# A change to a kernel

A Trainium2 kernel in raw Bass. Each change is traced through the code before it is run; then its result is given, and at the end why.

## The inputs

The reference program's inputs, by name, type and shape:

~~~text
L0_attn_states: float32 [4, 1024, 128]
L0_attn_Wq: float32 [128, 1024]
L0_attn_bq: float32 [1024]
L0_attn_Wk: float32 [128, 1024]
L0_attn_bk: float32 [1024]
L0_attn_Wv: float32 [128, 1024]
L0_attn_bv: float32 [1024]
L0_attn_Wo: float32 [1024, 128]
L0_attn_bo: float32 [128]
L0_ffn_q_w: float32 [128, 128]
L0_ffn_q_b: float32 [128]
L0_ffn_k_w: float32 [128, 64]
L0_ffn_k_b: float32 [64]
L0_ffn_v_w: float32 [128, 64]
L0_ffn_v_b: float32 [64]
L0_ffn_o_w: float32 [128, 128]
L0_ffn_o_b: float32 [128]
L0_ffn_router_w: float32 [128, 8]
L0_ffn_router_b: float32 [8]
L0_ffn_w1: float32 [8, 128, 256]
L0_ffn_b1: float32 [8, 256]
L0_ffn_w2: float32 [8, 256, 128]
L0_ffn_b2: float32 [8, 128]
~~~

## The kernel

This version passes the check below. Parts that the changes do not touch are left out, as marked.

~~~python
from contextlib import ExitStack
import concourse.bass as bass
from concourse import mybir
F32 = mybir.dt.float32
F16 = mybir.dt.float16
BF16 = mybir.dt.bfloat16
U32 = mybir.dt.uint32
ALU = mybir.AluOpType
ACT = mybir.ActivationFunctionType
AX = mybir.AxisListType
P = 128
B, S, D = 4, 1024, 128
T = S // P
NT = B * T
HALF = 512
H1, DH = 16, 64
PAIRS = H1 // 2
# ... lines 18 to 20 left out
LAT = H2 * KD
GH = 4
GROUPS = H2 // GH
# ... lines 24 to 27 left out
E, F = 8, 256
FC = F // P
# ... lines 30 to 41 left out
    def __init__(self, eng, sem, per=0, turn=0):
        self.eng, self.sem, self.n, self.turn = eng, sem, 0, turn
# ... lines 44 to 55 left out
def build(nc, states, Wq, bq, Wk, bk, Wv, bv, Wo, bo, q_w, q_b, k_w, k_b, v_w, v_b, o_w, o_b,
# ... lines 57 to 62 left out
    with ExitStack() as ctx:
        def sb(name, shape, dt=F32):
            return ctx.enter_context(nc.sbuf_tensor(name, shape, dt))
        def sem(name):
            return ctx.enter_context(nc.semaphore(name))
        apart = sem("apart")
        def wait_apart(eng, semaphore, count):
            if not isinstance(count, int) or count > 0:
                eng.wait_ge(semaphore, count)
                eng.sem_inc(apart, 1)
        psum = ctx.enter_context(nc.psum_tensor("psum", [P, 8 * HALF], F32))
        def bank(n, count=1):
            return psum[:, n * HALF:(n + count) * HALF]
        X = sb("X", [P, NT, D])
        acc = sb("acc", [P, NT, D])
        hs = sb("hs", [P, NT, D])
        ident = sb("ident", [P, P])
# ... lines 80 to 101 left out
            def take(self, words, dt=F32):
                v = arena[:, self.at:self.at + words]
                self.at += words
                assert self.at <= self.end, self.at
                return v if dt == F32 else v.bitcast(dt)
# ... lines 107 to 132 left out
        with nc.Block() as block:
            @block.sync
            def _(sp):
                for b in range(B):
                    sp.dma_start(X[:, b * T:(b + 1) * T, :], x_dram[:, b * T:(b + 1) * T, :]).then_inc(x_in[b], 16)
# ... lines 138 to 147 left out
            def _(act):
# ... lines 149 to 155 left out
                for dst, src in ((bo_b, bo), (vb_b, v_b), (ob_b, o_b), (rb_b, router_b)):
                    act.dma_start(dst[:, :], src.partition_broadcast(P)).then_inc(small_in, 16)
# ... lines 158 to 163 left out
                for b in range(B):
                    act.wait_ge(xt_ps, b + 1)
                    nc.scalar.copy(xT_all[:, b, 0, :], bank(2 * b, 2)).then_inc(xt_hi, 1)
                act.wait_ge(biasT_ps, 1)
                act.wait_ge(xt_lo, 1)
                nc.scalar.copy(qk_bias, bank(0)[:, 0:2 * PAIRS].rearrange("p (t n) -> p t n", t=2)).then_inc(a0s, 1)
                nc.scalar.copy(b1T[:, :], bank(0)[:, 2 * PAIRS:2 * PAIRS + E * FC]).then_inc(a0s, 1)
                act.wait_ge(small_in, 16 * SMALL)
                for t in range(2):
                    half = slice(t * LAT, (t + 1) * LAT)
                    nc.scalar.copy(w_lat[:, half].rearrange("p (d h) -> p d h", d=KD),
                                   w_lat_in[:, half].rearrange("p (h d) -> p d h", d=KD)).then_inc(a0s, 1)
                nc.scalar.copy(acc[:, :, :], bo_b[:, :].unsqueeze(1).to_broadcast([P, NT, D])).then_inc(a0s, 1)
                act.wait_ge(a0s, 5)
            @block.gpsimd
            def _(pool):
                nc.gpsimd.memset(ident[:, :], 0.0).then_inc(consts0, 1)
# ... lines 181 to 188 left out
                nc.gpsimd.tensor_copy(identb[:, :], ident[:, :]).then_inc(consts, 1)
                pool.wait_ge(consts, 6)
                for b in range(B):
                    now = slice(b * T, (b + 1) * T)
                    pool.wait_ge(mv0, b + 1)
                    nc.gpsimd.tensor_scalar(rstd[:, now], mv[:, now, 1], EPS, None, ALU.add).then_inc(p0, 1)
# ... lines 195 to 197 left out
            def _(dve):
# ... lines 199 to 205 left out
                for b in range(B):
                    dve.wait_ge(x_in[b], 16)
                    norm_stats(dve, steps, lambda t: X[:, b * T + t, :], b).then_inc(mv0, 1)
# ... lines 209 to 218 left out
                nc.vector.scalar_tensor_tensor(
                    W_all[32:64, :, VSLOT + 2, :], vbias[32:64, :].rearrange("p (n c) -> p n c", n=PAIRS), WSCALE,
                    rows[32:64], ALU.mult, ALU.subtract).then_inc(wlo_done, 1)
# ... lines 222 to 291 left out
        with nc.Block() as block:
            @block.sync
            def _(sp):
                def load_inputs(n):
                    if not isinstance(n, int) or n > 0:
                        sp.wait_ge(qk_done, 2 * n)
                    at = bass.ds(n % PAIRS, 1)
                    sp.dma_start(xT, xT_all[:, bass.ds(n // PAIRS, 1), :, :].rearrange("p a h s -> p (a h) s")
                                 ).then_inc(xt_in, 16)
                    sp.dma_start(w_v, W_all[:, at, VSLOT:NSLOT, :].rearrange("p a j c -> p (a j) c")).then_inc(wv_in, 16)
                    sp.dma_start(w_qk, W_all[:, at, 0:VSLOT, :].rearrange("p a j c -> p (a j) c")).then_inc(wqk_in, 16)
# ... lines 303 to 313 left out
                def load_o(n):
                    upto(sp, wo_done, n)
                    sp.dma_start(w_o, Wo[bass.ds((n % PAIRS) * P, P), :]).then_inc(wo_in, 16)
# ... lines 317 to 329 left out
            def _(pe):
# ... lines 331 to 363 left out
                def context(g, par):
                    for kt, q0, n, c in CAUSAL[g]:
                        half = q0 // HALF
                        first = g == half and kt == 0
# ... lines 368 to 441 left out
            def _(act):
                def tanh(n, j, par):
# ... lines 444 to 446 left out
                    bias = qk_bias[:, j, bass.ds(n % PAIRS, 1)]
                    nc.scalar.activation(qk_hi[j], PJ, ACT.Tanh, scale=1.0 / WSCALE, bias=bias).then_inc(tanh_done, 1)
                    wait_apart(act, lo_done, 2 * (n - 1) + j + 1)
                    nc.scalar.activation(qk_f32[j], PJ, ACT.Tanh, scale=1.0 / WSCALE, bias=bias).then_inc(tanh_done, 1)
# ... lines 451 to 489 left out
            def _(pool):
# ... lines 491 to 493 left out
                def mask(i, s, g):
                    wait_apart(pool, exp_done, 10 * i + 2 * g + s + 1)
                    tiles = probs[s][g].rearrange("p (a c) -> p a c", a=2)[:, :, 0:P]
# ... lines 497 to 500 left out
                def pair(i, par, first=False, last=False):
# ... lines 502 to 504 left out
                    for s in range(2):
                        pool.wait_ge(exp_done, 10 * i + 5 + s)
                        nc.gpsimd.tensor_tensor(sum_full[s], probs[s][1], probs[s][2], ALU.add).then_inc(full_summed, 1)
# ... lines 508 to 512 left out
            def _(dve):
# ... lines 514 to 518 left out
                def add_output(n):
# ... lines 520 to 525 left out
                    nc.vector.tensor_tensor(v, PJ.rearrange("p (t c) -> p t c", t=T), v, ALU.add).then_inc(acc_added, 1)
                def normalise(n, steps):
                    for half in range(2):
                        dve.wait_ge(den_done, 2 * n + half + 1)
# ... lines 530 to 540 left out
                    nc.vector.tensor_tensor(ctxT[:, HALF:], OUT[1], rden[:, HALF:], ALU.mult).then_inc(ctx_ready, 1)
                def pair(i, par, first=False, last=False):
# ... lines 543 to 552 left out
                    for s in range(2):
                        steps.now(n0 + 1 + s)
                        v = sum_lo[s][:, 3 * P:]
                        nc.vector.tensor_tensor(v, v, probs[s][0][:, 7 * P:], ALU.add).then_inc(lo_summed, 1)
# ... lines 557 to 630 left out
        def batch(v, b):
            return v[:, b * T:(b + 1) * T, :]
        with nc.Block() as block:
            @block.vector
            def _(dve):
                steps = Steps(dve, d2)
                def moments(src, b, turn):
                    at = 2 * b + turn
                    slot = (at % B) * T
# ... lines 640 to 642 left out
                    if at >= B:
                        dve.wait_ge(rstd2, at - B + 1)
# ... lines 645 to 647 left out
                def normed(dst, src, b, turn):
                    slot = ((2 * b + turn) % B) * T
                    dve.wait_ge(rstd2, 2 * b + turn + 1)
                    for t in range(T):
                        last = nc.vector.tensor_scalar(dst[:, t, :], src[:, t, :], mv[:, slot + t, 0:1],
                                                       rstd[:, slot + t:slot + t + 1], ALU.subtract, ALU.mult)
                    return last
                def latent(b):
                    dve.wait_ge(lv_ps, b + 1)
                    nc.vector.tensor_tensor(batch(lat_vals, b), bank(6 + b % 2).rearrange("p (t c) -> p t c", t=T),
                                            wide(vb_b[:, :]), ALU.add).then_inc(lv_ready, 1)
# ... lines 659 to 668 left out
                for b in range(B + 2):
# ... lines 670 to 672 left out
                    if b == 0:
                        nc.vector.tensor_tensor(head_rows, ident[:, MAXROW:MAXROW + GH], ident[:, MAXROW + GH:MAXROW + 2 * GH],
                                                ALU.add).then_inc(init3h, 1)
                        dve.wait_ge(init3h, 1)
                        nc.vector.tensor_tensor(head_rows, head_rows, ident[:, MAXROW + 2 * GH:MAXROW + 3 * GH],
                                                ALU.add).then_inc(init3h, 1)
                    if 1 <= b <= B:
                        normed(batch(hs, b - 1), batch(X, b - 1), b - 1, 1).then_inc(hs_ready, 1)
                    if b < B:
                        normed(batch(acc, b), batch(acc, b), b, 0).then_inc(normed2, 1)
# ... lines 683 to 690 left out
            def _(pool):
                def inverse_deviation(b, turn):
                    at = 2 * b + turn
                    now = slice((at % B) * T, (at % B + 1) * T)
                    pool.wait_ge(stats2, at + 1)
                    if at >= B:
                        pool.wait_ge(normed2 if turn == 0 else hs_ready, (at - B) // 2 + 1)
                    nc.gpsimd.tensor_scalar(rstd[:, now], mv[:, now, 1], EPS, None, ALU.add).then_inc(pow2, 1)
                    pool.wait_ge(pow2, at + 1)
                    nc.gpsimd.tensor_tensor(rstd[:, now], rstd[:, now], mhalf[:, now], ALU.pow).then_inc(rstd2, 1)
                def keys(b):
# ... lines 702 to 706 left out
                    nc.gpsimd.tensor_tensor(kpm[:, HALF:], k[:, 0:HALF], k[:, HALF:], ALU.subtract).then_inc(kpm_ready, 1)
# ... lines 708 to 717 left out
                for b in range(B + 2):
# ... lines 719 to 722 left out
                    if b < B:
                        pool.wait_ge(normed2, b + 1)
                        nc.gpsimd.tensor_tensor(batch(X, b), batch(X, b), batch(acc, b), ALU.add).then_inc(x_added, 1)
                        inverse_deviation(b, 1)
                        pool.wait_ge(x_added, b + 1)
                        nc.gpsimd.tensor_copy(batch(acc, b), wide(ob_b[:, :])).then_inc(acc_set, 1)
# ... lines 729 to 737 left out
            def _(act):
                for b in range(B):
                    nc.scalar.activation(batch(acc, b), batch(acc, b), ACT.Tanh).then_inc(tanh2, 1)
# ... lines 741 to 753 left out
                def queries_keys(b):
# ... lines 755 to 758 left out
                    nc.scalar.copy(hsT[m], bank(2 * m, 2)).then_inc(hsT_ready, 1)
# ... lines 760 to 764 left out
                    nc.scalar.activation(qk[m], bank(4, 2), ACT.Identity, bias=b_lat[:, 0:1]).then_inc(qk_ready, 1)
                    nc.scalar.activation(qk_part[m][0], bank(4, 2), ACT.Identity, bias=b_lat[:, 0:1]
                                         ).then_inc(part_ready[0], 1)
                def parts(b):
                    m = b % 2
                    act.wait_ge(kpm_ready, b + 1)
                    nc.scalar.copy(kpm_part[m][0], kpm).then_inc(kpm_part_ready[0], 1)
                    act.wait_ge(rest_ready, b + 1)
                    nc.scalar.copy(qk_part[m][1], qk_rest).then_inc(part_ready[1], 1)
                    act.wait_ge(kpm_rest_ready, b + 1)
                    nc.scalar.copy(kpm_part[m][1], kpm_rest).then_inc(kpm_part_ready[1], 1)
# ... lines 776 to 848 left out
        def unit(n, u):
            m = AHEAD + 2 * u
            return n + m // UNITS, m % UNITS
        def batch_tiles(v, n, first, count):
            if isinstance(n, int):
                at = (n // GROUPS) * T + first
                return v[:, at:at + count, :]
            return v[:, bass.ds((n // GROUPS) * T + first, count), :]
        with nc.Block() as block:
            @block.sync
            def _(sp):
# ... lines 860 to 867 left out
                def load_ow(n, par):
                    at = (n % GROUPS) * GH * KD
# ... lines 870 to 894 left out
            def _(pool):
                def take_values(n, par):
                    at = (n % GROUPS) * GH * KD
# ... lines 898 to 911 left out
                for k, parts in enumerate((w1_parts, w2_parts)):
                    pool.wait_ge(experts_got, 16 * (k + 1))
                    nc.gpsimd.tensor_scalar(experts_in, experts_in, WSCALE, None, ALU.mult).then_inc(w_split, 1)
# ... lines 915 to 924 left out
            def _(pe):
                def scores(n, par, u, j):
                    half, kt, at = u // T, u % T, GH * u + j
# ... lines 928 to 931 left out
                def values(n, par, u):
                    half, kt = u // T, u % T
# ... lines 934 to 942 left out
                def maxima(par, m, slot):
                    qt, j = m // GH, m % GH
                    k = kpm_rows[par] if m % 2 else k_rows[par]
                    for h in range(2):
                        last = nc.tensor.matmul(slot[:, h * HALF:(h + 1) * HALF], q_rows[par][:, j, qt * P:(qt + 1) * P],
                                                k[:, j, h * HALF:(h + 1) * HALF], start=True, stop=True)
# ... lines 949 to 963 left out
                def group(n, par, first=False, last=False):
                    for u in range(STEPS3):
                        if u % T == 0:
                            pe.wait_ge(tops_ready, 2 * n + u // T + 1)
                        g, m = unit(0, u)
                        units = not (last and g)
                        before = UNITS * n + AHEAD + 2 * u
                        if g and m == 0 and not last:
                            pe.wait_ge(qk_in[1 - par], 16 * QK_DMAS * ((n + 1) // 2 + 1))
                            if not first:
# ... lines 974 to 976 left out
                        def products():
                            if u > 0:
                                values(n, par, u - 1)
                            elif not first:
# ... lines 981 to 983 left out
                        if u == PROJECT1 + 1 and not first:
                            pe.wait_ge(proj3_added, 2 * n)
                        elif u == TURN1 + 1:
                            pe.wait_ge(topT_read, 2 * n + 2)
                        elif u == PROJECT0 + 1:
                            pe.wait_ge(proj3_added, 2 * n + 1)
                        elif u == TURN0 + 1 and not last:
                            pe.wait_ge(topT_read, 2 * n + 3)
                        elif units:
# ... lines 993 to 999 left out
                        if u == PROJECT1 and not first:
# ... lines 1001 to 1018 left out
                group(0, 0, first=True)
                group(1, 1)
                with pe.Fori(1, N2 // 2 - 1) as k:
# ... lines 1022 to 1028 left out
            def _(act):
                def difference_sizes(n, m, slot):
                    act.wait_ge(mx_done, UNITS * n + m + 1)
                    nc.scalar.activation(gap, slot[:, HALF:], ACT.Abs).then_inc(gap_ready, 1)
                def exp(n, u, j):
                    act.wait_ge(t_done, 64 * n + 4 * u + j + 1)
                    if j == 0:
                        if not isinstance(n, int) or n > 0 or u >= 2:
# ... lines 1037 to 1039 left out
                def top_rows_out(n, par, h):
                    act.wait_ge(topT_done, 2 * n + h + 1)
                    nc.scalar.copy(q_rows[par][MAXROW:MAXROW + PARTS * GH, 0, h * HALF:(h + 1) * HALF],
                                   TOPT.bitcast(BF16)[MAXROW:MAXROW + PARTS * GH, 0:HALF]).then_inc(topT_read, 1)
                def group(n, par, last=False):
                    for u in range(STEPS3):
# ... lines 1046 to 1052 left out
                        g, m = unit(0, u)
# ... lines 1054 to 1060 left out
                with act.Fori(1, N2 // 2 - 1) as k:
# ... lines 1062 to 1066 left out
            def _(dve):
                def maxima(n, m, slot):
                    if m in (0, UNITS // 2):
                        if not isinstance(n, int) or n > 0:
                            dve.wait_ge(parts_ready, 2 * n - 1 + (m > 0))
                    if m % 2 == 1:
                        wait_apart(dve, gap_ready, (UNITS * n + m + 1) // 2)
                        nc.vector.tensor_tensor_reduce(
                            out=gap, in0=slot[:, 0:HALF], in1=gap, scale=0.5, scalar=LOWEST, op0=ALU.add, op1=ALU.max,
                            accum_out=tops[:, m:m + 1]).then_inc(top_done, 1)
                    else:
                        dve.wait_ge(mx_done, UNITS * n + m + 1)
                        nc.vector.tensor_reduce(tops[:, m:m + 1], slot, AX.X, ALU.max).then_inc(top_done, 1)
# ... lines 1080 to 1083 left out
                def top_part0(n, h, steps):
                    dve.wait_ge(top_done, UNITS * n + 16 * (h + 1))
                    if not isinstance(n, int) or n > 0:
                        dve.wait_ge(topT_done, 2 * n - 1 + h)
                    steps.done(nc.vector.tensor_scalar(half_part(0, h), half_tops(tops, h), -1.0, None, ALU.mult))
                def top_left(h, steps):
                    steps.now()
                    steps.done(nc.vector.scalar_tensor_tensor(half_tops(top_rest, h), half_tops(tops, h), -1.0,
                                                              half_part(0, h), ALU.mult, ALU.subtract))
# ... lines 1093 to 1099 left out
                def spread_tops(n, par, h):
                    dve.wait_ge(topT_read, 2 * n + h + 1)
                    rows = q_rows[par][MAXROW:MAXROW + PARTS * GH, :, h * HALF:(h + 1) * HALF]
                    nc.vector.tensor_copy(rows[:, 1:, :], rows[:, 0:1, :].to_broadcast([PARTS * GH, GH - 1, HALF])
# ... lines 1104 to 1110 left out
                def normalise(n, h, steps):
                    steps.now()
                    if not isinstance(n, int) or n > 0 or h > 0:
                        dve.wait_ge(proj3_done, 2 * n + h)
                    steps.done(nc.vector.tensor_tensor(
                        out_norm.rearrange("p (b r) -> p b r", r=32)[:, :, 0:KD],
                        outT.rearrange("p (b r) -> p b r", r=32)[:, :, 0:KD],
                        out_rden.unsqueeze(2).to_broadcast([P, HALF // 32, KD]), ALU.mult))
# ... lines 1119 to 1121 left out
                def add(n, h):
                    dve.wait_ge(proj3_done, 2 * n + h + 1)
                    upto(dve, proj3_added, 2 * n + h)
                    v = batch_tiles(acc, n, 4 * h, 4)
                    nc.vector.tensor_tensor(v, PO.rearrange("p (t c) -> p t c", t=4), v, ALU.add).then_inc(proj3_added, 1)
                def group(n, par, first=False, last=False):
                    steps = Steps(dve, d3, D3, n)
                    if not first:
                        steps.base = steps.base - 2
                    for u in range(STEPS3):
                        g, m = unit(0, u)
# ... lines 1133 to 1147 left out
                        if u == 0 and not first:
                            read_outputs(n - 1, 1)
                        if u == 1 and not first:
                            normalise(n - 1, 1, steps)
                        if u == PROJECT1 and not first:
                            add(n - 1, 1)
# ... lines 1154 to 1157 left out
                        if u == PROJECT0:
                            add(n, 0)
# ... lines 1160 to 1169 left out
                        if u == 0 and not first:
                            invert(n - 1, 1, steps)
                        if u == 1 and not first:
# ... lines 1173 to 1177 left out
                    assert steps.n == D3 - 2 * first - 3 * last, steps.n
# ... lines 1179 to 1184 left out
                        top_part1(0, start)
                        top_part2(0, start)
                spread_tops(0, 0, 0)
                group(0, 0, first=True)
                group(1, 1)
                with dve.Fori(1, N2 // 2 - 1) as k:
                    for par in range(2):
                        group(2 * k + par, par)
                group(N2 - 2, 0)
                group(N2 - 1, 1, last=True)
                read_outputs(N2 - 1, 1)
                end = Steps(dve, d3s, 3, 1)
                invert(N2 - 1, 1, end)
                normalise(N2 - 1, 1, end)
# ... lines 1199 to 1206 stand in the diff
        sorted8 = a4.take(NT * E).rearrange("p (t e) -> p t e", t=NT)
        index8 = a4.take(NT * E, U32).rearrange("p (t e) -> p t e", t=NT)
        index_f = a4.take(NT * 2).rearrange("p (t k) -> p t k", t=NT)
        picked = a4.take(NT * E).rearrange("p (t e) -> p t e", t=NT)
        row_top, row_sum, row_rcp = (a4.take(NT) for _ in range(3))
        shift = a4.take(NT)
        w1_e = [a4.take(F, F16).rearrange("p (h f) -> p h f", h=2) for _ in range(2)]
        w2_e = [a4.take(FC * D, F16).rearrange("p (h c d) -> p h c d", h=2, c=FC) for _ in range(2)]
# ... lines 1215 to 1224 stand in the diff
        w1_ready = [sem(f"w1_ready{m}") for m in range(2)]
# ... lines 1226 to 1237 stand in the diff
        with nc.Block() as block:
            @block.sync
            def _(sp):
                def load(e, par):
                    sp.dma_start(w1_e[par], w1_parts[:, bass.ds(e, 1), :, :].rearrange("p a h f -> p (a h) f")
                                 ).then_inc(w1_ready[par], 16)
                    sp.dma_start(w2_e[par].rearrange("p h c d -> p h (c d)"),
                                 w2_parts[:, bass.ds(e, 1), :, :].rearrange("p a h f -> p (a h) f")
# ... lines 1246 to 1274 stand in the diff
                    n = B * e + b
                    if b == 0:
                        pe.wait_ge(w1_ready[par], 16 * (e // 2 + 1))
# ... lines 1278 to 1284 stand in the diff
                            passes = ((0, 0), (0, 1), (1, 0))
                            for m, (w, x) in enumerate(passes):
                                last = nc.tensor.matmul(HP[c][:, half * HALF:(half + 1) * HALF],
                                                        w1_e[par][:, w, c * P:(c + 1) * P], mT[:, x, tok],
                                                        start=(m == 0), stop=(m == 2))
                        last.then_inc(h_done, 1)
                def output(n, par, slot):
# ... lines 1292 to 1297 stand in the diff
                    for t in range(T):
                        tok = slice(t * P, (t + 1) * P)
                        for c in range(FC):
                            passes = ((act_hi, 0), (act_hi, 1), (act_lo, 0))
                            for m, (h, w) in enumerate(passes):
# ... lines 1303 to 1348 stand in the diff
                output(N4 - 1, 1, 1)
            @block.scalar
# ... lines 1351 to 1361 stand in the diff
                        if c == 0 and (not isinstance(n, int) or n >= 2):
                            act.wait_ge(y_done, n - 1)
                        wait_apart(act, h_done, FC * n + c + 1)
                        at = FC * e + c
                        bias = b1T[:, at:at + 1] if isinstance(e, int) else b1T[:, bass.ds(at, 1)]
# ... lines 1367 to 1405 stand in the diff
                    nc.gpsimd.tensor_scalar(shift[:, now], mv[:, now, 0], -1.0, None, ALU.mult).then_inc(pow5, 1)
                    nc.gpsimd.tensor_scalar(rstd[:, now], mv[:, now, 1], EPS, None, ALU.add).then_inc(pow5, 1)
                    pool.wait_ge(pow5, 2 * b + 2)
# ... lines 1409 to 1414 stand in the diff
                def step(ins):
                    steps.done(ins)
# ... lines 1417 to 1427 stand in the diff
                        dve.wait_ge(gelu_done, FC * n + c + 1)
                        nc.vector.tensor_tensor(act_lo[slot][c], act_f32[slot][c], act_hi[slot][c], ALU.subtract
                                                ).then_inc(act_split, 1)
# ... lines 1431 to 1437 stand in the diff
                        last = nc.vector.scalar_tensor_tensor(hs[:, t, :], YP[b % 2][:, (t % T) * P:(t % T + 1) * P], c,
# ... lines 1439 to 1456 stand in the diff
                step(nc.vector.tensor_tensor(logits, logits, over_e(row_rcp), ALU.mult))
# ... lines 1458 to 1468 stand in the diff
                    step(nc.vector.tensor_tensor(dst, wide(iota_e[:, :], NT), over_e(index_f[:, :, k]), ALU.is_equal))
                    step(nc.vector.tensor_tensor(dst, dst, over_e(sorted8[:, :, k]), ALU.mult))
# ... lines 1471 to 1500 stand in the diff
                        add(e, b)
                for b in range(B):
                    if b < B - 1:
                        low_act(N4 - B + b + 1, (b + 1) % 2)
                    add(E - 1, b)
                    dve.wait_ge(y_added, N4 - B + b + 1)
                    for t in range(b * T, (b + 1) * T):
                        steps.done(nc.vector.bn_stats(stats[:, t, :], hs[:, t, :]))
                    steps.now()
# ... lines 1510 to 1517 stand in the diff
        "L0_ffn_v_b", "L0_ffn_o_w", "L0_ffn_o_b", "L0_ffn_router_w", "L0_ffn_router_b", "L0_ffn_w1", "L0_ffn_b1",
        "L0_ffn_w2", "L0_ffn_b2"]
def kernel(**inputs):
    import numpy as np
    from concourse import bacc
    from concourse.bass_utils import run_bass_kernel_spmd
    nc = bacc.Bacc("TRN2", target_bir_lowering=False, num_devices=1)
    arrays, args = {}, []
    for name in _INS:
        a = np.ascontiguousarray(inputs[name])
        arrays[f"in_{name}"] = a
        args.append(nc.dram_tensor(f"in_{name}", a.shape, mybir.dt.from_np(a.dtype), kind="ExternalInput").ap())
    out = nc.dram_tensor("out_x", (B, S, D), F32, kind="ExternalOutput").ap()
    build(nc, *args, out)
    r = run_bass_kernel_spmd(nc, [arrays], core_ids=[0])
    return r.results[0]["out_x"]
~~~

## The check

Each version is built for the chip and then run in the instruction-level simulator with its race detector on. The run must end, and the outputs must be finite and agree with the reference within bounds. A version can fail by a data race, a semaphore race, a deadlock, NaN or inf, wrong values, a read of memory that it has not written, or a refusal by the build. The simulator fills memory that was never written with NaN and refuses most reads of bytes that still belong to an earlier tile.

## Change 1, to the kernel above

~~~diff
--- before.py
+++ after.py
@@ -1199,8 +1199,9 @@
                 turn_outputs(end)
                 add(N2 - 1, 1)
         a4 = Arena()
+        TC = P // E
         mT = a4.take(B * S, F16).rearrange("p (h t) -> p h t", h=2)
-        mT_b = [a4.take(S) for _ in range(2)]
+        mT_b = [a4.take(S) for _ in range(B)]
         cw = a4.take(E * NT).rearrange("p (e t) -> p e t", e=E)
         c_tok = a4.take(NT * E).rearrange("p (t e) -> p t e", t=NT)
         logits = a4.take(NT * E).rearrange("p (t e) -> p t e", t=NT)
@@ -1215,10 +1216,12 @@
         act_f32 = [[a4.take(S) for _ in range(FC)] for _ in range(2)]
         act_hi = [[a4.take(S // 2, F16) for _ in range(FC)] for _ in range(2)]
         act_lo = [[a4.take(S // 2, F16) for _ in range(FC)] for _ in range(2)]
-        c_rows = a4.take(S)
-        b2_pad = a4.take(D)
+        cT = a4.take(2 * P)
+        b2_diag = a4.take(TC * D).rearrange("p (t d) -> p t d", t=TC)
         HP = [bank(0, 2), bank(2, 2)]
         YP = [bank(4, 2), bank(6, 2)]
+        LOGITS = [bank(n)[:, 0:T * E] for n in (4, 6, 5, 7)]
+        TURNED = [*YP, *HP]
         mT_ps, mT_ready, mhi_ready, mlo_ready = sem("mT_ps"), sem("mT_ready"), sem("mhi_ready"), sem("mlo_ready")
         lg_ps, lg_ready, exp4, cen4, d4, cw_ready = (sem("lg_ps"), sem("lg_ready"), sem("exp4"), sem("cen4"), sem("d4"),
                                                      sem("cw_ready"))
@@ -1226,12 +1229,13 @@
         w2_ready = [sem(f"w2_ready{m}") for m in range(2)]
         h_done, gelu_done, y_done, y_added = sem("h_done"), sem("gelu_done"), sem("y_done"), sem("y_added")
         act_split = sem("act_split")
-        cT_ps, cT_ready, b2_done, b2_added, pad4 = sem("cT_ps"), sem("cT_ready"), sem("b2_done"), sem("b2_added"), sem("pad4")
+        diag_clear, cT_ps, cT_ready, b2_done, b2_added = (sem("diag_clear"), sem("cT_ps"), sem("cT_ready"), sem("b2_done"),
+                                                          sem("b2_added"))
         stats5, pow5, rstd5, normed5, out_ready, d5 = (sem("stats5"), sem("pow5"), sem("rstd5"), sem("normed5"),
                                                        sem("out_ready"), sem("d5"))
         dve_normed5, b2_in, stored = sem("dve_normed5"), sem("b2_in"), sem("stored")
+        last_out_ready = sem("last_out_ready")
         N4 = E * B
-        BIASES_AT = 2 * B - 1
         HT = T // 2
         def over_e(col):
             return col.unsqueeze(2).to_broadcast([P, NT, E])
@@ -1246,29 +1250,32 @@
                                  ).then_inc(w2_ready[par], 16)
                 for e in range(2):
                     load(e, e)
-                sp.wait_ge(pad4, 2)
-                sp.dma_start(b2_pad[0:E, :], b2).then_inc(b2_in, 16)
+                sp.wait_ge(diag_clear, 1)
+                for t in range(TC):
+                    sp.dma_start(b2_diag[t * E:(t + 1) * E, t, :], b2).then_inc(b2_in, 16)
                 with sp.Fori(1, E // 2) as k:
                     for par in range(2):
                         sp.wait_ge(y_done, B * (2 * k + par - 1))
                         load(2 * k + par, par)
                 for b in range(B):
                     now = slice(b * T, (b + 1) * T)
-                    sp.wait_ge(out_ready, b + 1)
+                    if b < B - 1:
+                        sp.wait_ge(out_ready, b + 1)
+                    else:
+                        sp.wait_ge(last_out_ready, 1)
                     sp.dma_start(out_dram[:, now, :], X[:, now, :]).then_inc(stored, 16)
                 sp.wait_ge(stored, 16 * B)
             @block.tensor
             def _(pe):
                 def turn_inputs(b):
-                    if b >= 2:
-                        pe.wait_ge(lg_ready, b - 1)
                     for t in range(T):
-                        last = nc.tensor.transpose(YP[b % 2][:, t * P:(t + 1) * P], acc[:, b * T + t, :], ident[:, :])
+                        last = nc.tensor.transpose(TURNED[b][:, t * P:(t + 1) * P], acc[:, b * T + t, :], ident[:, :])
                     last.then_inc(mT_ps, 1)
                 def route(b):
-                    pe.wait_ge(mhi_ready, b + 1)
+                    pe.wait_ge(mT_ready, b + 1)
+                    pe.wait_ge(mhi_ready, b % 2 + 1)
                     for t in range(T):
-                        last = nc.tensor.matmul(YP[b % 2][:, t * E:(t + 1) * E], mT_b[b % 2][:, t * P:(t + 1) * P],
+                        last = nc.tensor.matmul(LOGITS[b][:, t * E:(t + 1) * E], mT_b[b][:, t * P:(t + 1) * P],
                                                 w_router[:, :], start=True, stop=True, skip_group_check=True)
                     last.then_inc(lg_ps, 1)
                 def hidden(e, par, b, first):
@@ -1278,7 +1285,11 @@
                     if isinstance(e, int) and e == 0:
                         pe.wait_ge(mlo_ready, b + 1)
                     for c in range(FC):
-                        if not first:
+                        if first:
+                            pe.wait_ge(mhi_ready, c + 3)
+                        elif c == 0 and isinstance(n, int) and n == B:
+                            pe.wait_ge(cT_ready, 1)
+                        else:
                             pe.wait_ge(gelu_done, FC * (n - 1) + c + 1)
                         for half in range(2):
                             tok = slice(b * S + half * HALF, b * S + (half + 1) * HALF)
@@ -1292,6 +1303,8 @@
                     pe.wait_ge(act_split, FC * (n + 1))
                     if isinstance(n, int) and n < 2:
                         pe.wait_ge(lg_ready, n + 3)
+                    elif isinstance(n, int) and B <= n < 2 * B - 1:
+                        pe.wait_ge(b2_added, n - B + 1)
                     else:
                         pe.wait_ge(y_added, n - 1)
                     pe.wait_ge(w2_ready[par], 16 * (n // (2 * B) + 1))
@@ -1303,46 +1316,44 @@
                                 last = nc.tensor.matmul(YP[slot][:, tok], h[slot][c][:, tok], w2_e[par][:, w, c, :],
                                                         start=(c == 0 and m == 0), stop=(c == FC - 1 and m == 2))
                     last.then_inc(y_done, 1)
-                def biases():
-                    pe.wait_ge(b2_in, 16)
-                    for b in range(B):
-                        slot = YP[(b + 1) % 2]
-                        if b < 2:
-                            pe.wait_ge(y_added, BIASES_AT + b - 1)
-                        else:
-                            pe.wait_ge(b2_added, b - 1)
-                        if b == 0:
-                            pe.wait_ge(cw_ready, 1)
-                        for t in range(T):
-                            last = nc.tensor.transpose(slot[0:E, t * P:(t + 1) * P], c_tok[:, b * T + t, :], ident[:, :])
-                        last.then_inc(cT_ps, 1)
-                        pe.wait_ge(cT_ready, b + 1)
-                        for t in range(T):
-                            last = nc.tensor.matmul(slot[:, t * P:(t + 1) * P], c_rows[:, t * P:(t + 1) * P], b2_pad,
-                                                    start=True, stop=True)
-                        last.then_inc(b2_done, 1)
-                    pe.wait_ge(b2_added, B)
-                def expert(e, par):
+                def turn_weights():
+                    pe.wait_ge(cw_ready, 1)
+                    pe.wait_ge(gelu_done, FC * B - 1)
+                    for k in range(2):
+                        last = nc.tensor.transpose(HP[0][:, k * P:(k + 1) * P],
+                                                   c_tok[:, k * TC:(k + 1) * TC, :].rearrange("p t e -> p (t e)"), ident[:, :])
+                    last.then_inc(cT_ps, 1)
+                def bias(b):
+                    pe.wait_ge(y_added, B + b - 1)
+                    if b == 0:
+                        pe.wait_ge(b2_in, 16 * TC)
+                    k, at = b * T // TC, b * T % TC
+                    for half in range(2):
+                        first = at + half * T // 2
+                        last = nc.tensor.matmul(YP[b % 2][:, half * HALF:(half + 1) * HALF], cT[:, k * P:(k + 1) * P],
+                                                b2_diag[:, first:first + T // 2, :].rearrange("p t d -> p (t d)"),
+                                                start=True, stop=True)
+                    last.then_inc(b2_done, 1)
+                def expert(e, par, biases=False):
                     for b in range(B):
                         hidden(e, par, b, False)
                         output(B * e + b - 1, par if b > 0 else 1 - par, (b - 1) % 2)
-                turn_inputs(0)
-                turn_inputs(1)
-                route(0)
+                        if biases:
+                            bias(b)
+                for b in range(B):
+                    turn_inputs(b)
+                for b in range(B):
+                    route(b)
                 hidden(0, 0, 0, True)
-                turn_inputs(2)
-                route(1)
                 hidden(0, 0, 1, False)
-                turn_inputs(3)
-                route(2)
-                route(3)
                 output(0, 0, 0)
                 hidden(0, 0, 2, False)
                 output(1, 0, 1)
                 hidden(0, 0, 3, False)
+                turn_weights()
                 output(2, 0, 0)
-                expert(1, 1)
-                biases()
+                expert(1, 1, biases=True)
+                pe.wait_ge(b2_added, B)
                 with pe.Fori(1, E // 2) as k:
                     for par in range(2):
                         expert(2 * k + par, par)
@@ -1351,11 +1362,9 @@
             def _(act):
                 def inputs(b):
                     act.wait_ge(mT_ps, b + 1)
-                    if b >= 2:
-                        act.wait_ge(lg_ps, b - 1)
-                        act.wait_ge(mlo_ready, b - 1)
-                    nc.scalar.copy(mT_b[b % 2], YP[b % 2]).then_inc(mT_ready, 1)
-                    nc.scalar.copy(mT[:, 0, b * S:(b + 1) * S], YP[b % 2]).then_inc(mhi_ready, 1)
+                    nc.scalar.copy(mT_b[b], TURNED[b]).then_inc(mT_ready, 1)
+                def inputs_hi(b):
+                    nc.scalar.copy(mT[:, 0, b * S:(b + 1) * S], TURNED[b]).then_inc(mhi_ready, 1)
                 def unit(e, b):
                     n = B * e + b
                     for c in range(FC):
@@ -1367,39 +1376,40 @@
                         nc.scalar.activation(act_hi[b % 2][c], HP[c], ACT.Gelu, scale=1.0 / WSCALE, bias=bias)
                         nc.scalar.activation(act_f32[b % 2][c], HP[c], ACT.Gelu, scale=1.0 / WSCALE, bias=bias
                                              ).then_inc(gelu_done, 1)
-                def normed(b):
+                def normed(b, tiles):
                     act.wait_ge(rstd5, 2 * b + 2)
-                    for t in range(b * T, b * T + HT):
+                    for t in range(b * T, b * T + tiles):
                         last = nc.scalar.activation(hs[:, t, :], hs[:, t, :], ACT.Identity, scale=rstd[:, t:t + 1],
                                                     bias=shift[:, t:t + 1])
                     last.then_inc(normed5, 1)
                 inputs(0)
+                inputs_hi(0)
                 inputs(1)
-                unit(0, 0)
+                inputs_hi(1)
                 inputs(2)
-                unit(0, 1)
                 inputs(3)
+                inputs_hi(2)
+                inputs_hi(3)
                 act.wait_ge(cen4, 1)
                 nc.scalar.activation(logits, logits, ACT.Exp).then_inc(exp4, 1)
-                unit(0, 2)
-                unit(0, 3)
-                for b in range(B):
-                    unit(1, b)
-                for b in range(B):
-                    act.wait_ge(cT_ps, b + 1)
-                    act.wait_ge(pad4, 2)
-                    if b > 0:
-                        act.wait_ge(b2_done, b)
-                    nc.scalar.copy(c_rows[0:E, :], YP[(b + 1) % 2][0:E, :]).then_inc(cT_ready, 1)
+                for e in range(2):
+                    for b in range(B):
+                        unit(e, b)
+                    if e == 0:
+                        act.wait_ge(cT_ps, 1)
+                        nc.scalar.copy(cT, HP[0][:, 0:2 * P]).then_inc(cT_ready, 1)
                 with act.Fori(2, E) as e:
                     for b in range(B):
                         unit(e, b)
-                for b in range(B):
-                    normed(b)
+                for b in range(B - 1):
+                    normed(b, T)
+                normed(B - 1, HT)
             @block.gpsimd
             def _(pool):
-                nc.gpsimd.memset(c_rows, 0.0).then_inc(pad4, 1)
-                nc.gpsimd.memset(b2_pad, 0.0).then_inc(pad4, 1)
+                nc.gpsimd.memset(b2_diag, 0.0).then_inc(diag_clear, 1)
+                def residual(b):
+                    pool.wait_ge(normed5, b + 1)
+                    nc.gpsimd.tensor_tensor(batch(X, b), batch(X, b), batch(hs, b), ALU.add).then_inc(out_ready, 1)
                 for b in range(B):
                     now = slice(b * T, (b + 1) * T)
                     pool.wait_ge(stats5, b + 1)
@@ -1409,6 +1419,8 @@
                     nc.gpsimd.tensor_tensor(rstd[:, now], rstd[:, now], mhalf[:, now], ALU.pow).then_inc(rstd5, 1)
                     pool.wait_ge(rstd5, 2 * b + 1)
                     nc.gpsimd.tensor_tensor(shift[:, now], shift[:, now], rstd[:, now], ALU.mult).then_inc(rstd5, 1)
+                    if b > 0:
+                        residual(b - 1)
             @block.vector
             def _(dve):
                 steps = Steps(dve, d4)
@@ -1417,11 +1429,11 @@
                     steps.now()
                 def low(b):
                     dve.wait_ge(mhi_ready, b + 1)
-                    nc.vector.tensor_tensor(mT[:, 1, b * S:(b + 1) * S], mT_b[b % 2], mT[:, 0, b * S:(b + 1) * S],
+                    nc.vector.tensor_tensor(mT[:, 1, b * S:(b + 1) * S], mT_b[b], mT[:, 0, b * S:(b + 1) * S],
                                             ALU.subtract).then_inc(mlo_ready, 1)
                 def take_logits(b):
                     dve.wait_ge(lg_ps, b + 1)
-                    nc.vector.tensor_tensor(batch(logits, b), YP[b % 2][:, 0:T * E].rearrange("p (t e) -> p t e", t=T),
+                    nc.vector.tensor_tensor(batch(logits, b), LOGITS[b].rearrange("p (t e) -> p t e", t=T),
                                             wide(rb_b[:, :]), ALU.add).then_inc(lg_ready, 1)
                 def low_act(n, slot):
                     for c in range(FC):
@@ -1431,7 +1443,9 @@
                 def add(e, b):
                     n = B * e + b
                     dve.wait_ge(y_done, n + 1)
-                    if not isinstance(n, int) or n >= B:
+                    if isinstance(e, int) and e == 1:
+                        dve.wait_ge(b2_added, b + 1)
+                    elif not isinstance(n, int) or n >= B:
                         dve.wait_ge(y_added, n - B + 1)
                     for t in range(b * T, (b + 1) * T):
                         c = cw[:, e, t:t + 1] if isinstance(e, int) else cw[:, bass.ds(e, 1), t]
@@ -1439,18 +1453,16 @@
                                                               hs[:, t, :], ALU.mult, ALU.add)
                     last.then_inc(y_added, 1)
                 low(0)
+                take_logits(0)
                 low(1)
-                take_logits(0)
-                low(2)
                 take_logits(1)
-                low(3)
                 take_logits(2)
                 take_logits(3)
-                low_act(0, 0)
-                low_act(1, 1)
                 dve.wait_ge(lg_ready, B)
                 step(nc.vector.tensor_reduce(row_top, logits, AX.X, ALU.max))
                 nc.vector.tensor_tensor(logits, logits, over_e(row_top), ALU.subtract).then_inc(cen4, 1)
+                low(2)
+                low(3)
                 dve.wait_ge(exp4, 1)
                 step(nc.vector.tensor_reduce(row_sum, logits, AX.X, ALU.add))
                 step(nc.vector.reciprocal(row_rcp, row_sum))
@@ -1458,11 +1470,12 @@
                 for t in range(NT):
                     steps.done(nc.vector.max(sorted8[:, t, :], logits[:, t, :]))
                 steps.now()
+                low_act(0, 0)
                 for t in range(NT):
                     steps.done(nc.vector.max_index(index8[:, t, :], sorted8[:, t, :], logits[:, t, :]))
                 steps.now()
+                low_act(1, 1)
                 step(nc.vector.tensor_copy(index_f, index8[:, :, 0:2]))
-                low_act(2, 0)
                 step(nc.vector.scalar_tensor_tensor(row_sum, sorted8[:, :, 0], 1e-8, sorted8[:, :, 1], ALU.add, ALU.add))
                 step(nc.vector.reciprocal(row_rcp, row_sum))
                 for k, dst in ((0, c_tok), (1, picked)):
@@ -1471,30 +1484,30 @@
                 step(nc.vector.tensor_tensor(c_tok, c_tok, picked, ALU.add))
                 step(nc.vector.tensor_scalar(row_rcp, row_rcp, 0.3, None, ALU.mult))
                 nc.vector.tensor_tensor(c_tok, c_tok, over_e(row_rcp), ALU.mult).then_inc(cw_ready, 1)
+                low_act(2, 0)
                 dve.wait_ge(cw_ready, 1)
                 step(nc.vector.tensor_scalar(cw.rearrange("p e t -> p t e"), c_tok, 1.0 / WSCALE, None, ALU.mult))
+                def add_bias(b):
+                    dve.wait_ge(b2_done, b + 1)
+                    dve.wait_ge(y_added, b + 1)
+                    v = batch(hs, b)
+                    nc.vector.tensor_tensor(v, YP[b % 2].rearrange("p (t d) -> p t d", t=T), v, ALU.add).then_inc(b2_added, 1)
                 def finish(b):
                     dve.wait_ge(rstd5, 2 * b + 1)
                     for t in range(b * T + HT, (b + 1) * T):
                         last = nc.vector.tensor_scalar(hs[:, t, :], hs[:, t, :], mv[:, t, 0:1], rstd[:, t:t + 1],
                                                        ALU.subtract, ALU.mult)
                     last.then_inc(dve_normed5, 1)
-                    dve.wait_ge(dve_normed5, b + 1)
+                    dve.wait_ge(dve_normed5, 1)
                     dve.wait_ge(normed5, b + 1)
-                    nc.vector.tensor_tensor(batch(X, b), batch(X, b), batch(hs, b), ALU.add).then_inc(out_ready, 1)
+                    nc.vector.tensor_tensor(batch(X, b), batch(X, b), batch(hs, b), ALU.add).then_inc(last_out_ready, 1)
                 for e in range(2):
                     for b in range(B):
-                        if e == 1 and b == B - 1:
-                            for k in range(B):
-                                dve.wait_ge(b2_done, k + 1)
-                                dve.wait_ge(y_added, BIASES_AT)
-                                v = batch(hs, k)
-                                nc.vector.tensor_tensor(v, YP[(k + 1) % 2].rearrange("p (t d) -> p t d", t=T), v, ALU.add
-                                                        ).then_inc(b2_added, 1)
-                            dve.wait_ge(b2_added, B)
                         if B * e + b > 1:
                             low_act(B * e + b + 1, (b + 1) % 2)
                         add(e, b)
+                        if B * e + b in range(B - 1, 2 * B - 1):
+                            add_bias(B * e + b - (B - 1))
                 with dve.Fori(2, E - 1) as e:
                     for b in range(B):
                         low_act(B * e + b + 1, (b + 1) % 2)
@@ -1510,8 +1523,6 @@
                     for t in range(b * T, (b + 1) * T):
                         last = nc.vector.bn_aggr(mv[:, t, :], stats[:, t, :])
                     last.then_inc(stats5, 1)
-                    if b > 0:
-                        finish(b - 1)
                 finish(B - 1)
 _INS = ["L0_attn_states", "L0_attn_Wq", "L0_attn_bq", "L0_attn_Wk", "L0_attn_bk", "L0_attn_Wv", "L0_attn_bv",
         "L0_attn_Wo", "L0_attn_bo", "L0_ffn_q_w", "L0_ffn_q_b", "L0_ffn_k_w", "L0_ffn_k_b", "L0_ffn_v_w",
~~~

### Trace

1. Hunks in order.
- Arena: `TC = P // E` = 16; `mT_b` grows from 2 to 4 buffers.
- `c_rows`, `b2_pad` become `cT` [P, 256] and `b2_diag` [P, 16, 128]. `LOGITS` names banks 4, 6, 5, 7; `TURNED` is YP0, YP1, HP0, HP1 (banks 4-5, 6-7, 0-1, 2-3).
- Semaphores: `pad4` goes; `diag_clear` and `last_out_ready` come; `BIASES_AT` goes.
- Sync: 16 DMAs of `b2` into `b2_diag`; the last store waits on `last_out_ready`.
- PE: inputs, routing, `hidden` and `output` waits; `biases` becomes `turn_weights` and `bias`.
- ACT: `inputs` split in two, `cT` copy, `normed(b, tiles)`.
- Pool: new memset, `residual` adds.
- DVE: order of `low`/`low_act`, new `add_bias`, `finish` only for the last batch.

2. Space. Words: mT 4096, mT_b 4096, six tables of 256 (1536), small 192, weights 1024, act_f32 4096, act_hi and act_lo 4096, cT and b2_diag 2304. That makes 21440 words, 85760 bytes; growth is 3200 words. `assert self.at <= self.end` guards it, but the arena's size is left out, so no total can be formed.

3. Turning inputs. PE writes `TURNED[0..3]` without a wait: four disjoint bank pairs, first use in this block. ACT runs `inputs(0)`, hi(0), inputs(1), hi(1), inputs(2), inputs(3), hi(2), hi(3), each input on `mT_ps` >= b+1. No buffer is reused, so the removed `lg_ready`, `lg_ps` and `mlo_ready` waits have nothing left to guard: `mT_b[b]` has one writer and one generation.

4. Can `route` overwrite a bank ACT still reads? Route 0 writes bank 4 after `mT_ready` 1 and `mhi_ready` 1, so both reads of YP0 are over. Route 1 writes bank 6 after `mhi_ready` 2. Route 2 writes bank 5, again YP0; `b % 2 + 1` = 1 and `mT_ready` 3 supplies `mT_b[2]`. Route 3 writes bank 7 after `mhi_ready` 2 and `mT_ready` 4. DVE reads each logits set in a bank of its own, so `take_logits(0)` on bank 4 does not meet route 2 on bank 5. The Trainium skill's page on PSUM makes any two engines in one bank and quadrant at once an error; no such pair appears here.

5. First `hidden`. HP0 is still input 2 and HP1 input 3. `pe.wait_ge(mhi_ready, c + 3)` asks 3 for c=0 and 4 for c=1; hi(2) is the third increment and hi(3) the fourth, and the copies to `mT_b` come earlier on the same ACT queue, which the skill calls strict FIFO. The `mlo_ready` 1 wait is met by `low(0)`, which waits only on `mhi_ready` 1.

6. Does the start deadlock? DVE: low(0), take_logits(0), low(1), take_logits 1 to 3, max, `cen4`, low(2), low(3), then `exp4`. ACT reaches `cen4` after all inputs, with no dependence on low(2). PE's hidden(1) needs `mlo_ready` 2 and `gelu_done` 1; ACT gives the latter after Exp. `output(0)` needs `act_split` 2 from `low_act(0, 0)`, placed after the maxima, with `lg_ready` 3 covering logits 0 and 2 in YP0. `output(1)` needs `lg_ready` 4, covering banks 6 and 7. hidden(2) needs `mlo_ready` 3, given before `exp4`. The chain moves.

7. `turn_weights`. It waits `cw_ready` 1 and `gelu_done` 7. Unit 3, c=0 is increment 2*3+1 = 7, so HP0 has been read; ACT may still read HP1, banks 2-3, while PE writes bank 0. Unit(0,3) needs `y_done` 2, and `output(1)` precedes hidden(3) on PE. DVE gives `cw_ready` before `low_act(2, 0)`, needing only gelu 4 for `low_act(1, 1)`. ACT then takes `cT_ps` 1 after unit(0,3) and copies 256 columns. hidden n=4, c=0 waits `cT_ready` 1, so HP0 is free; c=1 waits `gelu_done` 8.

8. Are the bias values right? `c_tok[:, k*16:(k+1)*16, :]` is 16*8 = 128 columns, transposed so row t*8+e of `cT` holds tile k*16+t, expert e. `b2_diag[t*E:(t+1)*E, t, :]` holds `b2` on the diagonal and zeros elsewhere, so the product for column block t is the sum over e. For b=0..3, k = 0,0,1,1 and at = 0,8,0,8; `half * T // 2` is 0 or 4, giving 512 columns, one bank. Zeros come from the Pool memset before `diag_clear`, which SP awaits; PE awaits `16 * TC` = 256, the total of all sixteen DMAs, so no partial count stands for completion.

9. YP through expert 1, by hand.
- output(3) into YP1 waits `y_added` 2 (add 1 read YP1). bias(0) into YP0 waits `y_added` 3 (add 2 read it).
- DVE: low_act(4), add(0,3), add_bias(0) gives `b2_added` 1. output(4) into YP0 waits exactly 1.
- bias(1) into YP1 waits `y_added` 4. add_bias(1) gives 2; output(5) waits 2.
- bias(2) waits `y_added` 5, output(6) waits `b2_added` 3, bias(3) waits `y_added` 6.
- output(7) is in the loop, n a register, so it asks only `y_added` 6, which does not cover add_bias(3) on YP1. The PE wait `b2_added` B before the loop does.

10. Is there a cycle here? low_act(4) needs unit(1,0), so hidden(4), hence `cT_ready`, and `y_done` 3, hence output(2), whose `y_added` 1 and `act_split` 6 precede on DVE. add_bias(0) blocks DVE until bias(0), which needs output(3) with `act_split` 8, already given by low_act(3), and `y_added` 3. Next: low_act(5) needs hidden(5), after bias(0) on PE, and `y_done` 4. For the last, low_act(7) needs hidden(7) and `y_done` 6; add(1,2) needs output(6); bias(3) follows; PE's wait for 4 is met. low_act(8) and output(7) then come from the loop's first trip.

11. `hs` order. add_bias(b) waits `y_added` b+1, the add of expert 0 to that batch; add(1,b) waits `b2_added` b+1; add(2,b) waits `y_added` n-3, which is add(1,b). The read-modify-writes are chained.

12. The tail. ACT normalises batches 0 to 2 whole after `rstd5` 2b+2; Pool's residual(b-1) comes after it has issued batch b's rstd5 pair and waits `normed5` b, so no cycle forms. Batch 3 is split: ACT takes four tiles, DVE four; `finish(3)` waits `dve_normed5` 1 (its single increment) and `normed5` 4. `out_ready` comes from Pool alone, reaching 3; `last_out_ready` from DVE alone. No counter has two incrementing engines. Operands are all SBUF on Pool, as its lack of PSUM access requires.

13. DVE reordering. The `low_act` calls sit after `steps.now()` or a `step`, and touch only act buffers. act_lo[0] for unit 2 is written after gelu 5, which ACT issues only after `y_done` 1. Sound.

14. Weighing. No fault is met. The riskiest new access is output(7) over bias(3) in YP1, closed by `pe.wait_ge(b2_added, B)`. What remains open is the unseen arena size. The forecast is a pass.

Verdict before the run: it passes the check (chance of passing: 88 in 100).

### Result

The version passed the check.

## Why change 1 passed

A near version was refused by the build:

~~~text
ValueError: I-10329: Engine Pool is invalid for TensorScalarPtr instruction. Must be DVE. A scalar_tensor_tensor runs only on the Vector engine (DVE), and the compiler refuses the program. Use nc.vector.scalar_tensor_tensor
  line 1515, in kernel: build(nc, *args, out)
  line 1370, in build: @block.gpsimd
  line 1382, in _: last = nc.gpsimd.scalar_tensor_tensor(
~~~

From that version to this one (the hunks that bear on the fault; 11 others are left out):

~~~diff
--- before.py
+++ after.py
@@ -1294,4 +1304,6 @@
                     if isinstance(n, int) and n < 2:
                         pe.wait_ge(lg_ready, n + 3)
+                    elif isinstance(n, int) and B <= n < 2 * B - 1:
+                        pe.wait_ge(b2_added, n - B + 1)
                     else:
                         pe.wait_ge(y_added, n - 1)
@@ -1305,8 +1317,28 @@
                                                         start=(c == 0 and m == 0), stop=(c == FC - 1 and m == 2))
                     last.then_inc(y_done, 1)
-                def expert(e, par):
+                def turn_weights():
+                    pe.wait_ge(cw_ready, 1)
+                    pe.wait_ge(gelu_done, FC * B - 1)
+                    for k in range(2):
+                        last = nc.tensor.transpose(HP[0][:, k * P:(k + 1) * P],
+                                                   c_tok[:, k * TC:(k + 1) * TC, :].rearrange("p t e -> p (t e)"), ident[:, :])
+                    last.then_inc(cT_ps, 1)
+                def bias(b):
+                    pe.wait_ge(y_added, B + b - 1)
+                    if b == 0:
+                        pe.wait_ge(b2_in, 16 * TC)
+                    k, at = b * T // TC, b * T % TC
+                    for half in range(2):
+                        first = at + half * T // 2
+                        last = nc.tensor.matmul(YP[b % 2][:, half * HALF:(half + 1) * HALF], cT[:, k * P:(k + 1) * P],
+                                                b2_diag[:, first:first + T // 2, :].rearrange("p t d -> p (t d)"),
+                                                start=True, stop=True)
+                    last.then_inc(b2_done, 1)
+                def expert(e, par, biases=False):
                     for b in range(B):
                         hidden(e, par, b, False)
                         output(B * e + b - 1, par if b > 0 else 1 - par, (b - 1) % 2)
+                        if biases:
+                            bias(b)
                 for b in range(B):
                     turn_inputs(b)
@@ -1319,6 +1351,8 @@
                 output(1, 0, 1)
                 hidden(0, 0, 3, False)
+                turn_weights()
                 output(2, 0, 0)
-                expert(1, 1)
+                expert(1, 1, biases=True)
+                pe.wait_ge(b2_added, B)
                 with pe.Fori(1, E // 2) as k:
                     for par in range(2):
@@ -1370,22 +1407,5 @@
             @block.gpsimd
             def _(pool):
-                pool.wait_ge(b2_in, 16)
-                pool.wait_ge(cw_ready, 1)
-                pool.wait_ge(mT_ps, B)
-                for t in range(NT):
-                    last = nc.gpsimd.tensor_scalar(acc[:, t, :], b2_rows[:, 0, :], c_tok[:, t, 0:1], None, ALU.mult)
-                last.then_inc(b2_summed, 1)
-                with pool.Fori(1, E) as e:
-                    pool.wait_ge(b2_summed, e)
-                    pool.sem_inc(apart, 1)
-                    for t in range(NT):
-                        last = nc.gpsimd.scalar_tensor_tensor(
-                            acc[:, t, :], b2_rows[:, bass.ds(e, 1), :].rearrange("p a d -> p (a d)"),
-                            c_tok[:, t, bass.ds(e, 1)], acc[:, t, :], ALU.mult, ALU.add)
-                    last.then_inc(b2_summed, 1)
-                pool.wait_ge(b2_summed, E)
-                for b in range(B):
-                    pool.wait_ge(y_added, N4 - 2 * B + b + 1)
-                    nc.gpsimd.tensor_tensor(batch(hs, b), batch(hs, b), batch(acc, b), ALU.add).then_inc(b2_added, 1)
+                nc.gpsimd.memset(b2_diag, 0.0).then_inc(diag_clear, 1)
                 def residual(b):
                     pool.wait_ge(normed5, b + 1)
@@ -1465,7 +1485,12 @@
                 step(nc.vector.tensor_scalar(row_rcp, row_rcp, 0.3, None, ALU.mult))
                 nc.vector.tensor_tensor(c_tok, c_tok, over_e(row_rcp), ALU.mult).then_inc(cw_ready, 1)
+                low_act(2, 0)
                 dve.wait_ge(cw_ready, 1)
-                low_act(2, 0)
                 step(nc.vector.tensor_scalar(cw.rearrange("p e t -> p t e"), c_tok, 1.0 / WSCALE, None, ALU.mult))
+                def add_bias(b):
+                    dve.wait_ge(b2_done, b + 1)
+                    dve.wait_ge(y_added, b + 1)
+                    v = batch(hs, b)
+                    nc.vector.tensor_tensor(v, YP[b % 2].rearrange("p (t d) -> p t d", t=T), v, ALU.add).then_inc(b2_added, 1)
                 def finish(b):
                     dve.wait_ge(rstd5, 2 * b + 1)
@@ -1482,4 +1507,6 @@
                             low_act(B * e + b + 1, (b + 1) % 2)
                         add(e, b)
+                        if B * e + b in range(B - 1, 2 * B - 1):
+                            add_bias(B * e + b - (B - 1))
                 with dve.Fori(2, E - 1) as e:
                     for b in range(B):
~~~

The riskiest point is YP1 at the end of expert 1. `bias(3)` leaves its sum there, and `output(7)`, in the first loop trip with a register n, waits only `y_added` 6. `add_bias(3)` has to read YP1 first, and `pe.wait_ge(b2_added, B)` before the loop holds PE until it has. Earlier reuse is held by `pe.wait_ge(b2_added, n - B + 1)` for n = 4, 5, 6.

The near version failed elsewhere, at the build: "Engine Pool is invalid for TensorScalarPtr instruction. Must be DVE". Its Pool block weighted `b2_rows` with `nc.gpsimd.scalar_tensor_tensor(`; the message names that call. The deciding rule comes from the message alone: `scalar_tensor_tensor` runs only on DVE. Here the call is gone. PE forms the weighted sum in `bias`, DVE adds it with `nc.vector.tensor_tensor` in `add_bias`, and the removed Pool loop is replaced by one `memset` of `b2_diag`. The remaining `scalar_tensor_tensor` calls in the printed code are on `nc.vector`. How the near version would have run past the build is not run.

On a chip. No chip run of this version is shown, and a pass in the simulator leaves that open.

The trace in hindsight. Step 9 decided it: its counts of `y_added` and `b2_added` recount correctly, and it names the wait that covers `output(7)`. Step 13 is false: "The `low_act` calls sit after `steps.now()` or a `step`". `low_act(2, 0)` follows the plain `c_tok` multiply that increments `cw_ready`. Its buffers are still ordered, by `gelu_done` 5 after `y_done` 1. Step 10 is loose where it has `low_act(8)` come from the loop's first trip: DVE issues it in the unrolled pass, before its own loop, and only the unit it waits for, `hidden(8)` and its Gelu, lies in the first trips of PE and ACT; no cycle follows. Step 12's "No counter has two incrementing engines" is false as worded: `wait_apart` makes ACT, Pool and DVE all increment `apart`; for the tail's own counters it holds. Step 2 rested on the left-out arena size, and the build settles that it fits. Step 12 checks Pool's operands as SBUF but not which instructions Pool accepts, which is the point the near version broke on.

To carry over. When work moves between engines, check that the receiving engine accepts each instruction, here `scalar_tensor_tensor` on DVE only, and that the last unrolled use of a PSUM slot is covered either by the first loop trip's register-indexed wait or, as here, by a wait ahead of the loop.
